# Reordering the prelude across the DMA queue, Pool, Scalar and Vector engines, with a second tanh buffer for the Pool-side convolution units

A Trainium2 kernel in raw Bass, reviewed for correctness before it was run.

## The reference

~~~python
import numpy as np
import jax
import jax.numpy as jnp
def _softmax(x, axis=-1):
    return jax.nn.softmax(x, axis=axis)
def _gelu(x):
    return jax.nn.gelu(x, approximate=True)
def _silu(x):
    return jax.nn.silu(x)
def _sigmoid(x):
    return jax.nn.sigmoid(x)
def _layernorm(x, axis=-1, eps=1e-05):
    m = jnp.mean(x, axis=axis, keepdims=True)
    v = jnp.var(x, axis=axis, keepdims=True)
    return (x - m) / jnp.sqrt(v + eps)
def _scatter_add(tgt, idx, src, axis=0):
    return tgt.at[idx].add(src)
def _segment_sum(src, seg, n):
    return jax.ops.segment_sum(src, seg, n)
kernel_name = 'mk_sandwich_d1_jaxref_r8_547120'
def setup_inputs(seed: int=0):
    np.random.seed(seed)
    _w = jnp.asarray
    def _L0_attn_setup():
        import jax, jax.numpy as jnp
        import numpy as np
        H = 128
        P = 64
        G = 8
        N = 128
        CS = 128
        K = 4
        DIM = 512
        INTER = H * P
        CONV_DIM = INTER + 2 * G * N
        EPS = 1e-05
        def segment_sum(x):
            T = x.shape[-1]
            x = jnp.repeat(x[..., None], T, axis=-1)
            x = jnp.where(jnp.tril(jnp.ones((T, T), dtype=bool), -1), x, 0.0)
            s = jnp.cumsum(x, axis=-2)
            return jnp.where(jnp.tril(jnp.ones((T, T), dtype=bool), 0), s, -jnp.inf)
        key = jax.random.key(seed)
        ks = jax.random.split(key, 8)
        Bz, L = (1, 256)
        return {'hidden_states': jax.random.normal(ks[0], (Bz, L, DIM), jnp.float32), 'in_proj_w': jax.random.normal(ks[1], (INTER + CONV_DIM + H, DIM), jnp.float32) * 0.02, 'conv_w': jax.random.normal(ks[2], (CONV_DIM, 1, K), jnp.float32) * 0.2, 'conv_b': jnp.zeros((CONV_DIM,), jnp.float32), 'dt_bias': jnp.log(jnp.exp(jnp.linspace(0.001, 0.1, H)) - 1.0).astype(jnp.float32), 'A_log': jnp.log(jax.random.uniform(ks[3], (H,), jnp.float32, 1.0, 16.0)), 'D': jnp.ones((H,), jnp.float32), 'norm_w': jnp.ones((INTER,), jnp.float32), 'out_proj_w': jax.random.normal(ks[4], (DIM, INTER), jnp.float32) * 0.02}
    _L0_attn_in = _L0_attn_setup()
    def _L0_ffn_setup():
        import jax, jax.numpy as jnp
        import numpy as np
        HIDDEN = 512
        INTER = 1376
        def _ternary_quantize(w):
            scale = jnp.mean(jnp.abs(w))
            return jnp.clip(jnp.round(w / scale), -1.0, 1.0) * scale
        key = jax.random.key(seed)
        kx, kg, ku, kd = jax.random.split(key, 4)
        x = jax.random.normal(kx, (2, 256, HIDDEN), dtype=jnp.float32)
        w_gate = _ternary_quantize(jax.random.normal(kg, (INTER, HIDDEN), dtype=jnp.float32) * 0.02)
        w_up = _ternary_quantize(jax.random.normal(ku, (INTER, HIDDEN), dtype=jnp.float32) * 0.02)
        w_down = _ternary_quantize(jax.random.normal(kd, (HIDDEN, INTER), dtype=jnp.float32) * 0.02)
        return {'x': x, 'w_gate': w_gate, 'w_up': w_up, 'w_down': w_down}
    _L0_ffn_in = _L0_ffn_setup()
    _d = {'L0_attn_hidden_states': _L0_attn_in['hidden_states'], 'L0_attn_in_proj_w': _L0_attn_in['in_proj_w'], 'L0_attn_conv_w': _L0_attn_in['conv_w'], 'L0_attn_conv_b': _L0_attn_in['conv_b'], 'L0_attn_dt_bias': _L0_attn_in['dt_bias'], 'L0_attn_A_log': _L0_attn_in['A_log'], 'L0_attn_D': _L0_attn_in['D'], 'L0_attn_norm_w': _L0_attn_in['norm_w'], 'L0_attn_out_proj_w': _L0_attn_in['out_proj_w'], 'L0_ffn_w_gate': _L0_ffn_in['w_gate'], 'L0_ffn_w_up': _L0_ffn_in['w_up'], 'L0_ffn_w_down': _L0_ffn_in['w_down']}
    _x0 = _d['L0_attn_hidden_states']
    _d['L0_attn_hidden_states'] = jax.random.normal(jax.random.fold_in(jax.random.key(seed), 1), (1, 1024, 512), dtype=_x0.dtype)
    del _x0
    return _d
def reference(L0_attn_hidden_states, L0_attn_in_proj_w, L0_attn_conv_w, L0_attn_conv_b, L0_attn_dt_bias, L0_attn_A_log, L0_attn_D, L0_attn_norm_w, L0_attn_out_proj_w, L0_ffn_w_gate, L0_ffn_w_up, L0_ffn_w_down):
    def _L0_attn_ref(hidden_states, in_proj_w, conv_w, conv_b, dt_bias, A_log, D, norm_w, out_proj_w):
        import jax, jax.numpy as jnp
        import numpy as np
        H = 128
        P = 64
        G = 8
        N = 128
        CS = 128
        K = 4
        DIM = 512
        INTER = H * P
        CONV_DIM = INTER + 2 * G * N
        EPS = 1e-05
        def segment_sum(x):
            T = x.shape[-1]
            x = jnp.repeat(x[..., None], T, axis=-1)
            x = jnp.where(jnp.tril(jnp.ones((T, T), dtype=bool), -1), x, 0.0)
            s = jnp.cumsum(x, axis=-2)
            return jnp.where(jnp.tril(jnp.ones((T, T), dtype=bool), 0), s, -jnp.inf)
        Bz, L, _ = hidden_states.shape
        proj = hidden_states @ in_proj_w.T
        gate = proj[..., :INTER]
        hBC = proj[..., INTER:INTER + CONV_DIM]
        dt = proj[..., INTER + CONV_DIM:]
        xc = jnp.transpose(hBC, (0, 2, 1))
        xc = jax.lax.conv_general_dilated(xc, conv_w, (1,), [(K - 1, 0)], dimension_numbers=('NCH', 'OIH', 'NCH'), feature_group_count=CONV_DIM) + conv_b[None, :, None]
        hBC = jax.nn.silu(jnp.transpose(xc, (0, 2, 1)))
        x = hBC[..., :INTER].reshape(Bz, L, H, P)
        Bm = hBC[..., INTER:INTER + G * N].reshape(Bz, L, G, N)
        Cm = hBC[..., INTER + G * N:].reshape(Bz, L, G, N)
        Bm = jnp.repeat(Bm, H // G, axis=2)
        Cm = jnp.repeat(Cm, H // G, axis=2)
        dt = jax.nn.softplus(dt + dt_bias)
        A = -jnp.exp(A_log)
        D_residual = D[None, None, :, None] * x
        A_dt = A[None, None, :] * dt
        x_dt = x * dt[..., None]
        Cn = L // CS
        Ac = jnp.transpose(A_dt.reshape(Bz, Cn, CS, H), (0, 3, 1, 2))
        xch = x_dt.reshape(Bz, Cn, CS, H, P)
        Bch = Bm.reshape(Bz, Cn, CS, H, N)
        Cch = Cm.reshape(Bz, Cn, CS, H, N)
        A_cumsum = jnp.cumsum(Ac, axis=-1)
        Lmat = jnp.exp(segment_sum(Ac))
        Gm = jnp.einsum('bclhn,bcshn->bclsh', Cch, Bch)
        M = Gm * jnp.transpose(Lmat, (0, 2, 3, 4, 1))
        Y_diag = jnp.einsum('bclsh,bcshp->bclhp', M, xch)
        decay_states = jnp.exp(A_cumsum[..., -1:] - A_cumsum)
        B_decay = Bch * jnp.transpose(decay_states, (0, 2, 3, 1))[..., None]
        states = jnp.einsum('bclhn,bclhp->bchpn', B_decay, xch)
        states_cat = jnp.concatenate([jnp.zeros_like(states[:, :1]), states], axis=1)
        A_last = jnp.pad(A_cumsum[..., -1], ((0, 0), (0, 0), (1, 0)))
        decay_chunk = jnp.exp(segment_sum(A_last))
        new_states = jnp.einsum('bhij,bjhpn->bihpn', decay_chunk, states_cat)
        states = new_states[:, :-1]
        state_decay = jnp.transpose(jnp.exp(A_cumsum), (0, 2, 3, 1))
        Y_off = jnp.einsum('bclhn,bchpn->bclhp', Cch, states) * state_decay[..., None]
        y = (Y_diag + Y_off).reshape(Bz, L, H, P) + D_residual
        y = y.reshape(Bz, L, INTER)
        var = jnp.mean(jnp.square(y), axis=-1, keepdims=True)
        y = y * jax.lax.rsqrt(var + EPS) * norm_w
        y = y * jax.nn.silu(gate)
        return y @ out_proj_w.T
    def _L0_ffn_ref(x, w_gate, w_up, w_down):
        import jax, jax.numpy as jnp
        import numpy as np
        HIDDEN = 512
        INTER = 1376
        def _ternary_quantize(w):
            scale = jnp.mean(jnp.abs(w))
            return jnp.clip(jnp.round(w / scale), -1.0, 1.0) * scale
        xf = x.astype(jnp.float32) / 128.0
        gate = jnp.einsum('bsh,ih->bsi', xf, w_gate)
        up = jnp.einsum('bsh,ih->bsi', xf, w_up)
        inter = jax.nn.silu(gate) * up
        inter_q = jnp.trunc(jnp.clip(inter * 128.0, -128.0, 127.0)).astype(jnp.int8)
        down = jnp.einsum('bsi,hi->bsh', inter_q.astype(jnp.float32), w_down)
        out = jnp.trunc(jnp.clip(down * 128.0, -128.0, 127.0)).astype(jnp.int8)
        return out
    x = L0_attn_hidden_states
    x = x + _layernorm(_L0_attn_ref(_layernorm(x, axis=-1), L0_attn_in_proj_w, L0_attn_conv_w, L0_attn_conv_b, L0_attn_dt_bias, L0_attn_A_log, L0_attn_D, L0_attn_norm_w, L0_attn_out_proj_w), axis=-1)
    x = x + _layernorm(_L0_ffn_ref(_layernorm(x, axis=-1), L0_ffn_w_gate, L0_ffn_w_up, L0_ffn_w_down), axis=-1)
    return x
_drawn_inputs = setup_inputs
def setup_inputs(seed=0):
    import zlib
    import numpy as np
    out = dict(_drawn_inputs(seed))
    spreads = {'L0_attn_conv_b': (0.0, 0.1), 'L0_attn_D': (1.0, 0.2), 'L0_attn_norm_w': (1.0, 0.2)}
    factors = {}
    for name, (base, spread) in spreads.items():
        noise = np.random.default_rng([zlib.crc32(name.encode()), seed]).standard_normal(out[name].shape)
        drawn = base * np.exp(spread * noise) if base else spread * noise
        out[name] = jnp.asarray(drawn.astype(out[name].dtype))
    for name, factor in factors.items():
        out[name] = (out[name] * factor).astype(out[name].dtype)
    return out
~~~

## The kernel before

This version passed the check below.

Parts that the change does not touch are left out, as marked.

~~~python
from contextlib import ExitStack
import numpy as np
import concourse.bass as bass
from concourse import mybir
from concourse.alu_op_type import AluOpType as ALU
F32 = mybir.dt.float32
F32R = mybir.dt.float32r
ACT = mybir.ActivationFunctionType
TOK = 1024
DIM = 512
KT = DIM // 128
HEADS, HEAD_P, GROUPS, STATE = 128, 64, 8, 128
INTER = HEADS * HEAD_P
CHUNK = 128
NCH = TOK // CHUNK
HSTEPS = 2 * GROUPS
HH = HEADS // HSTEPS
HC = HH * HEAD_P
XT = HC // 128
SLOTS = HSTEPS * NCH
CONV_TILES = (INTER + 2 * GROUPS * STATE) // 128
DT_TILE = CONV_TILES
FF = 1376
FT = (FF + 127) // 128
FFN_TILE = DT_TILE + 1
LN_EPS = 1e-5
RMS_EPS = 1e-5
BIG = -1.0e30
LOG1P = (0.81093022, -0.288527112, 0.132609004, -0.0676876083, 0.0366354813,
         -0.0205715984, 0.0115760967, -0.00674296332, 0.0052534578, -0.00325637847)
ROUND = float(2 ** 23)
PRE = 7
POOL_UNITS = 2
UNIT_SLOTS = [0, 1, 3, 4, 6]
def build(nc, x, w_unit, w_gate, w_out, conv_wb, dt_bias, a_log, d_skip, w_down, out):
    acs_d = nc.dram_tensor("acs_scratch", (NCH, HEADS, CHUNK), F32, kind="Internal").ap()
    last_d = nc.dram_tensor("last_scratch", (1, NCH * HEADS), F32, kind="Internal").ap()
    tabs_d = nc.dram_tensor("tables_scratch", (HSTEPS, 128, 4 * NCH * HH), F32, kind="Internal").ap()
    e_last_d = nc.dram_tensor("chunk_decay_scratch", (HSTEPS, 128, NCH * HH), F32, kind="Internal").ap()
    outer = ExitStack()
    with outer:
# ... lines 42 to 50 left out
        sem = {n: outer.enter_context(nc.semaphore(n)) for n in names}
        def sb(stack, name, shape, dt=F32):
            return stack.enter_context(nc.sbuf_tensor(name, shape, dt))
# ... lines 54 to 72 left out
        psum = outer.enter_context(nc.psum_tensor("psum", [128, 8, 512], F32))
# ... lines 74 to 76 left out
def mamba(nc, sem, sb, o):
# ... lines 78 to 91 left out
    with inner:
# ... lines 93 to 124 left out
        last_bc = abc[1][:, :, :].rearrange("p h l -> p (h l)").rearrange("p (c h) -> p c h", c=NCH)
        tab_stage = xch[1][:, :, :].rearrange("p a n -> p (a n)").rearrange(
            "p (s k c h) -> p s k c h", s=HSTEPS, k=4, c=NCH)
        by_step = "p c (s h) -> p s c h"
        e_stage = bc_next[:, 0, :].rearrange("p (s c h) -> p s c h", s=HSTEPS, c=NCH)
        dts = bc_next[:, 1, :].rearrange("p (c h) -> p c h", c=NCH)
        acs_t = lm[1][:, :, :].rearrange("p h l -> p (h l)").rearrange("p (c h) -> p c h", c=NCH)
        p_dt = psum[:, 2:4, :].rearrange("p b n -> p (b n)").rearrange("p (c h) -> p c h", c=NCH)
        p_acs = psum[:, 4:6, :].rearrange("p b n -> p (b n)").rearrange("p (c h) -> p c h", c=NCH)
        prod_b = psum[:, 6:8, :].rearrange("p b n -> p (b n)")
        def pre_prod(u):
            return prod if u % 2 == 0 else prod_b
        tap_terms = [[xch[1][:, i, :] for i in range(3)], [bc[:, 0, :], bc[:, 1, :], xch[1][:, 3, :]]]
        COPIED = POOL_UNITS + 1
        prod_copy = acc[:, 0:2, :].rearrange("p b n -> p (b n)")
        pool_th = acc[:, 2:4, :].rearrange("p b n -> p (b n)")
        def conv_in(u):
            return prod_copy if u == COPIED else pre_prod(u)
        def conv_no(no):
            return no - 1 - POOL_UNITS
        def heads(ap):
            return ap.rearrange("p (h c) -> p h c", h=HH)
        def per_head(ap):
            return ap.unsqueeze(2).to_broadcast([128, HH, HEAD_P])
        def unit_no(g, half, i):
            return PRE + 10 * g + 5 * half + i
        def unit_tile(g, half, i):
            hs = 2 * g + half
            if i < XT:
                return (hs + 1) * XT + i
            return HSTEPS * XT + GROUPS * half + g + 1
# ... lines 156 to 159 left out
        PRE_TILES = [DT_TILE, 0, 1, 2, 3, HSTEPS * XT, HSTEPS * XT + GROUPS]
        PRE_DST = [None] + [xch[0][:, i, :] for i in range(XT)] + [bc[:, 0, :], bc[:, 1, :]]
# ... lines 162 to 174 left out
        LAST_UNIT = unit_no(GROUPS - 1, 0, XT - 1)
# ... lines 176 to 195 left out
        def _(sp):
            def load_unit(no, tile):
                place = unit_raw_of(no)[0]
                sp.dma_start(raws[place], w_unit[tile, :, :, :]).then_inc(sem[f"unit_in{place}"], 16)
            def load_abc(par, c, h0):
                src = acs_d[c, bass.ds(h0, HH), :].rearrange("h l -> (h l)").partition_broadcast(128)
                sp.dma_start(abc[par][:, :, :].rearrange("p h l -> p (h l)"), src).then_inc(sem[f"abc_in{par}"], 16)
# ... lines 203 to 213 left out
            load_unit(1, PRE_TILES[1])
            sp.dma_start(hcol[:, 0:1], dt_bias.rearrange("(h a) -> h a", a=1)).then_inc(sem["small_in"], 16)
            sp.dma_start(hcol[:, 1:2], a_log.rearrange("(h a) -> h a", a=1)).then_inc(sem["small_in"], 16)
            sp.dma_start(cw[:, :, :], conv_wb).then_inc(sem["cw_in"], 16)
            sp.dma_start(raw[:, 0:KT * HC], w_gate[0, :, :]).then_inc(sem["raw_in"], 16)
            for u in range(2, PRE):
                sp.wait_ge(sem["unit_l"], u - 1)
                load_unit(u, PRE_TILES[u])
            sp.wait_ge(sem["scan"], NCH)
            sp.dma_start(acs_d.rearrange("c h l -> h c l"), cum).then_inc(sem["acs_out"], 16)
            sp.wait_ge(sem["nacs"], 1)
            sp.dma_start(last_d, acs_t[127:128, :, :].rearrange("p c h -> p (c h)")).then_inc(sem["last_out"], 16)
            sp.wait_ge(sem["last_out"], 16)
            sp.dma_start(abc[1][:, :, :].rearrange("p h l -> p (h l)"),
                         last_d[0, :].partition_broadcast(128)).then_inc(sem["last_in"], 16)
            for u in range(PRE, PRE + 2):
                sp.wait_ge(sem["unit_l"], u - 1)
                load_unit(u, unit_tile(0, 0, u - PRE))
            sp.wait_ge(sem["gate_l"], KT)
            sp.dma_start(raw[:, :], w_out[0, :, :]).then_inc(sem["raw_in"], 16)
            sp.wait_ge(sem["dtdec"], 1)
            sp.dma_start(tabs_d.rearrange("s p n -> p s n"),
                         xch[1][:, :, :].rearrange("p a n -> p (a n)").rearrange("p (s n) -> p s n", s=HSTEPS)
                         ).then_inc(sem["tabs_out"], 16)
            sp.wait_ge(sem["acs_out"], 16)
            sp.wait_ge(sem["dtacs_t"], 2)
            load_abc(0, 0, 0)
            sp.wait_ge(sem["e_last"], 1)
            sp.dma_start(e_last_d.rearrange("s p n -> p s n"),
                         bc_next[:, 0, :].rearrange("p (s n) -> p s n", s=HSTEPS)).then_inc(sem["tabs_out"], 16)
            load_abc(1, 1, 0)
            sp.wait_ge(sem["tabs_out"], 32)
            load_tabs(0, 0)
            def group(g, first, last):
                for half in range(2):
                    for c in range(NCH):
                        n = 16 * g + 8 * half + c
                        hs = 2 * g + half
                        more = not (last and half)
                        if last and half == 1 and c == 0:
                            sp.wait_ge(sem["xtr"], n)
                            sp.dma_start(x1, x.rearrange("(c p) d -> p c d", p=128)).then_inc(sem["f_x"], 16)
                        if last and half == 1 and c in (0, 1):
                            sp.wait_ge(sem["unit_l"], LAST_UNIT + 1 + c)
                            load_unit(LAST_UNIT + 1 + c, FFN_TILE + c)
                        if c == 1 and more:
                            if not (first and half == 0):
                                sp.wait_ge(sem["y"], n - 1)
                            load_tabs(1 - half, hs + 1)
                            sp.wait_ge(sem["out_l"], XT * (hs + 1))
                            sp.dma_start(raw[:, 0:KT * HC], w_gate[hs + 1, :, :]).then_inc(sem["raw_in"], 16)
                        if c == 6 and more:
                            sp.wait_ge(sem["gate_l"], KT * (hs + 2))
                            sp.dma_start(raw[:, :], w_out[hs + 1, :, :]).then_inc(sem["raw_in"], 16)
                        if c < 6 or more:
                            sp.wait_ge(sem["lmat"], n + 1)
# ... lines 270 to 279 left out
        def _(pool):
# ... lines 281 to 283 left out
            pool.affine_select(out=ident[:, :], in_=ident[:, :], compare_op=ALU.not_equal, fill=1.0, base=0,
                               pattern=[[-1, 128]], channel_multiplier=1).then_inc(sem["ident_ready"], 1)
            def low(dst, src, high, done):
                pool.tensor_tensor(dst, src, high.bitcast(F32), ALU.subtract).then_inc(sem[done], 1)
            def unit_low(no, buf, prelude):
                pool.wait_ge(sem["unit_h"], no + 1)
                if prelude is None or prelude >= 2:
# ... lines 291 to 295 left out
            def carry_wait():
                pool.sem_inc(sem["waited"], 1)
            def out_scale(hs):
                pool.wait_ge(sem["raw_in"], 16 * (2 * hs + 2))
                carry_wait()
                for i in range(XT):
                    tile = raw[:, i * DIM:(i + 1) * DIM]
                    pool.tensor_scalar(tile, tile, raw[:, XT * DIM + i:XT * DIM + i + 1], 0.5,
                                       ALU.mult, ALU.mult).then_inc(sem["out_scaled"], 1)
            def out_low(hs):
                for i in range(XT):
                    pool.wait_ge(sem["out_h"], XT * hs + i + 1)
                    low(out_wl[:, i, :], raw[:, i * DIM:(i + 1) * DIM], out_wh[:, i, :], "out_l")
            def finish_pool(c):
                for k, ready, done, src, dst in ((c - 2, "f_veps", "f_rstd", veps, rstd), (c - 3, "f_veps1", "f_rstd1", veps2, rstd2)):
                    if 0 <= k < NCH:
                        pool.wait_ge(sem[ready], k + 1)
                        pool.tensor_tensor(dst[:, k:k + 1], src[:, k:k + 1], mhalf[:, k:k + 1], ALU.pow).then_inc(sem[done], 1)
            def mask(n, c, filled):
                pool.wait_ge(sem[f"abc_in{c % 2}"], 16 * filled)
                carry_wait()
                a = abc[c % 2][:, :, :]
                pool.affine_select(out=a, in_=a, compare_op=ALU.is_ge, fill=BIG, base=0,
                                   pattern=[[0, HH], [1, CHUNK]], channel_multiplier=-1).then_inc(sem["masked"], 1)
            pool.wait_ge(sem["mhalf"], 1)
            for i in range(2):
                hx = slice(i * NCH // 2, (i + 1) * NCH // 2)
                pool.wait_ge(sem["eps_var"], i + 1)
                pool.tensor_tensor(rstd[:, hx], veps[:, hx], mhalf[:, hx], ALU.pow).then_inc(sem["rstd"], 1)
            unit_low(0, 0, 0)
            unit_low(1, 1, 1)
            unit_low(2, 0, 2)
            unit_low(3, 1, 3)
            for u in range(1, 1 + POOL_UNITS):
                dst = PRE_DST[u]
                for j in (1, 2, 3):
                    pool.wait_ge(sem["p_tap0"], 4 * u)
                    if j > 1:
                        pool.wait_ge(sem["p_tap"], 3 * (u - 1) + j - 1)
                    pool.tensor_tensor(dst[:, j:TOK], dst[:, j:TOK], tap_terms[u - 1][j - 1][:, 0:TOK - j],
                                       ALU.add).then_inc(sem["p_tap"], 1)
                unit_low(u + 3, (u + 3) % 2, u + 3)
                pool.wait_ge(sem["p_tanh"], 2 * u)
                pool.tensor_tensor(dst, pool_th, dst, ALU.mult).then_inc(sem["p_done"], 1)
            unit_low(6, 0, 6)
            for k in range(KT):
                gate_low(0, 0, k)
            unit_low(PRE, PRE % 2, None)
            mask(0, 0, 1)
            out_scale(0)
            def group(g, first, last):
                for half in range(2):
                    for c in range(NCH):
                        n = 16 * g + 8 * half + c
                        hs = 2 * g + half
                        start = first and half == 0 and c == 0
                        tb = tabs[half]
                        if last and half == 1:
                            finish_pool(c)
                        pool.wait_ge(sem["xtok"], n + 1)
                        if c == 0:
                            pool.wait_ge(sem[f"tab_in{half}"], 48 * (g + 1))
                        if c < NCH - 1:
                            if not start:
                                pool.wait_ge(sem["states"], 7 * hs + c)
                            pool.tensor_tensor(heads(xdec[:, :]), heads(xtok[:, :]), per_head(tb[:, 2, c, :]),
                                               ALU.mult).then_inc(sem["xdec"], 1)
                        if not start:
                            pool.wait_ge(sem["ydiag"], n)
                        pool.tensor_tensor(heads(xdt[:, :]), heads(xtok[:, :]),
                                           per_head(tb[:, 3, c, :]), ALU.mult).then_inc(sem["xdt"], 1)
                        if not start:
                            skip_added(pool, hs - 1 if c == 0 else hs, n - 1, (c - 1) % NCH)
                        else:
                            pool.wait_ge(sem["unit_l"], PRE + 1)
                        pool.tensor_tensor(heads(xskip[:, :]), heads(xtok[:, :]), per_head(dskip[half][:, :]),
                                           ALU.mult).then_inc(sem["xskip"], 1)
                        more = not (last and half)
                        if c < NCH - 1 or more:
                            mask(n + 1, (c + 1) % 2, 8 * g + (8 * half + c + 1) // 2 + 1)
                        s = split_in(c, half, last)
                        if s is not None:
                            gs, hf = norm_half(g, s[0])
                            unit_low(unit_no(gs, hf, s[1]), unit_buf(hf, s[1]), None)
                        if last and half == 1 and c in (1, 3):
                            u = LAST_UNIT + 1 + c // 2
                            unit_low(u, u % 2, None)
                        if c == 0:
                            out_low(hs)
                        if 2 <= c < 2 + KT and more:
                            gate_low(hs + 1, 1 - half, c - 2)
                        if c == 7 and more:
                            out_scale(hs + 1)
            groups(pool, group)
            for c in range(NCH, NCH + 3):
                finish_pool(c)
            pool.wait_ge(sem["waited"], SLOTS + HSTEPS)
        @block.scalar
        def _(act):
            def unit_high(no, buf, early):
                place, filled = unit_raw_of(no)
                act.wait_ge(sem[f"unit_in{place}"], 16 * filled)
                if not early:
                    act.wait_ge(sem["unit_ready"], no - 1)
                act.activation(unit_wh[buf][:, :, :], raws[place], ACT.Copy).then_inc(sem["unit_h"], 1)
            def tap0(no, w, dst, prod=prod, done="tap0"):
                act.wait_ge(sem["unit_ready"], no + 1)
                act.activation(dst, prod, ACT.Identity, bias=w[:, 4:5], scale=w[:, 3:4]).then_inc(sem[done], 1)
            def tanh_unit(k, dst):
                act.wait_ge(sem["tap"], 3 * (k + 1))
                if not (isinstance(k, int) and k == 0):
                    act.wait_ge(sem["unit_done"], k)
                act.activation(th_u[:, :], dst, ACT.Tanh).then_inc(sem["tanh_u"], 1)
            def gate_high(hs, par, k):
                act.wait_ge(sem["raw_in"], 16 * (2 * hs + 1))
                act.activation(gate_wh[par][:, k, :], raw[:, k * HC:(k + 1) * HC], ACT.Copy).then_inc(sem["gate_h"], 1)
            def out_high(hs):
                for i in range(XT):
                    act.wait_ge(sem["out_scaled"], XT * hs + i + 1)
                    act.activation(out_wh[:, i, :], raw[:, i * DIM:(i + 1) * DIM], ACT.Copy).then_inc(sem["out_h"], 1)
            def decays(n, c, half, g):
                act.wait_ge(sem["masked"], n + 1)
# ... lines 418 to 422 left out
            def tok_copies(n):
                act.wait_ge(sem["xtr"], n + 1)
                act.activation(xtok[:, :], p_tr, ACT.Copy).then_inc(sem["xtok"], 1)
                act.wait_ge(sem["bg"], n + 1)
                act.activation(gb[:, :, :].rearrange("p a n -> p (a n)"), p_bg, ACT.Copy).then_inc(sem["gb"], 1)
            def z_high(m):
                act.wait_ge(sem["ztr"], m + 1)
                act.activation(zt_h[:, :, :].rearrange("p a n -> p (a n)"), p_tr, ACT.Copy).then_inc(sem["zh"], 1)
            def finish_act(c):
                k = c - 4
                if 0 <= k < NCH:
                    act.wait_ge(sem["f_xnt"], k + 1)
                    act.activation(xt_h[:, :, k * CHUNK:(k + 1) * CHUNK],
                                   psum[:, k % 2, :].rearrange("p (k n) -> p k n", k=KT), ACT.Copy).then_inc(sem["f_xth"], 1)
            def square(m):
                act.wait_ge(sem["z"], m + 1)
# ... lines 439 to 441 left out
            for c in range(NCH):
                act.wait_ge(sem["xn_t"], c + 1)
                act.activation(xt_h[:, :, c * CHUNK:(c + 1) * CHUNK],
                               psum[:, 2 + c % 4, :].rearrange("p (k n) -> p k n", k=KT), ACT.Copy).then_inc(sem["xt_h"], 1)
            act.wait_ge(sem["small_in"], 32)
            act.activation(hcol[:, 2:3], hcol[:, 1:2], ACT.Exp).then_inc(sem["neg_a"], 1)
            for k in range(KT):
                gate_high(0, 0, k)
            act.wait_ge(sem["unit_ready"], 1)
            act.activation(soft, p_prod3, ACT.Identity, bias=hcol[:, 0:1]).then_inc(sem["dt_lin"], 1)
            act.wait_ge(sem["dt_lin"], 1)
            act.activation(a_dt, soft, ACT.Abs).then_inc(sem["dt_abs"], 1)
            act.wait_ge(sem["dt_abs"], 1)
            act.activation(a_dt, a_dt, ACT.Exp, scale=-1.0).then_inc(sem["dt_exp"], 1)
            unit_high(2, 0, False)
            unit_high(3, 1, False)
            def pre_tap0(u):
                act.wait_ge(sem["cw_half"], 1)
                w = cw[:, PRE_TILES[u], :]
                if u <= POOL_UNITS:
                    act.wait_ge(sem["unit_ready"], u + 1)
                    for j in (1, 2, 3):
                        act.activation(tap_terms[u - 1][j - 1], pre_prod(u), ACT.Copy, scale=w[:, 3 - j:4 - j]).then_inc(sem["p_tap0"], 1)
                if u == COPIED:
                    act.wait_ge(sem["unit_ready"], u + 1)
                    act.activation(prod_copy, pre_prod(u), ACT.Copy)
                tap0(u, w, PRE_DST[u], pre_prod(u), "p_tap0" if u <= POOL_UNITS else "tap0")
            def pool_tanh(u):
                act.wait_ge(sem["p_tap"], 3 * u)
                if u > 1:
                    act.wait_ge(sem["p_done"], u - 1)
                act.activation(pool_th, PRE_DST[u], ACT.Tanh).then_inc(sem["p_tanh"], 1)
                act.wait_ge(sem["p_tanh"], 2 * u - 1)
                act.activation(pool_th, pool_th, ACT.Copy, bias=1.0).then_inc(sem["p_tanh"], 1)
            pre_tap0(1)
            unit_high(4, 0, False)
            pre_tap0(2)
            pool_tanh(1)
            unit_high(5, 1, False)
            pre_tap0(3)
            unit_high(6, 0, False)
            pre_tap0(4)
            pool_tanh(2)
            tanh_unit(conv_no(3), PRE_DST[3])
            act.wait_ge(sem["nacs"], 1)
            act.activation(tab_stage[:, :, 1, :, :], acs_t.rearrange(by_step, s=HSTEPS), ACT.Exp).then_inc(sem["e_tab"], 1)
            pre_tap0(5)
            tanh_unit(conv_no(4), PRE_DST[4])
            act.wait_ge(sem["decay_in"], 1)
            act.activation(acs_t, acs_t, ACT.Exp).then_inc(sem["decay"], 1)
            act.activation(e_stage, last_bc.rearrange(by_step, s=HSTEPS), ACT.Exp).then_inc(sem["e_last"], 1)
            tanh_unit(conv_no(5), PRE_DST[5])
            unit_high(PRE, PRE % 2, False)
            pre_tap0(6)
            tanh_unit(conv_no(6), PRE_DST[6])
            act.wait_ge(sem["dtacs_t"], 2)
            decays(0, 0, 0, 0)
            tok_copies(0)
            def group(g, first, last):
                for half in range(2):
                    for c in range(NCH):
                        n = 16 * g + 8 * half + c
                        hs = 2 * g + half
                        start = first and half == 0 and c == 0
                        more = not (last and half)
                        unit = UNIT_SLOTS.index(c) if c in UNIT_SLOTS and UNIT_SLOTS.index(c) < units(half, last) else None
                        s = split_in(c, half, last)
                        if s is not None:
                            gs, hf = norm_half(g, s[0])
# ... lines 511 to 526 left out
                        if not start:
                            if not (first and half == 0 and c == 1):
                                act.wait_ge(sem["outp"], n - 1)
                            z_high(n - 1)
                        act.wait_ge(sem["gate_ready"], n + 1)
                        if not start:
                            act.wait_ge(sem["ztr"], n)
                        act.activation(zg[:, :], p_gate, ACT.Tanh, scale=0.5).then_inc(sem["gate_tanh"], 1)
                        if 2 <= c < 2 + KT and more:
                            gate_high(hs + 1, 1 - half, c - 2)
                        if unit is not None:
                            tanh_unit(conv_no(no), unit_dst(half, unit))
                        if c < NCH - 1 or more:
                            g2, h2 = norm_half(g, half + (c + 1) // NCH)
                            if not start:
                                act.wait_ge(sem["ydiag"], n)
                            decays(n + 1, (c + 1) % NCH, h2 % 2, g2)
                        if c == 0:
                            if not start:
                                act.wait_ge(sem["outp"], n)
                            out_high(hs)
                        if last and half == 1:
                            finish_act(c)
                        if c < NCH - 1 or more:
                            act.wait_ge(sem["xskip"], n + 1)
                            act.wait_ge(sem["mmat"], n + 1)
                            tok_copies(n + 1)
            groups(act, group)
            square(SLOTS - 1)
            act.wait_ge(sem["outp"], SLOTS - 1)
            z_high(SLOTS - 1)
            for c in range(NCH, NCH + 4):
                finish_act(c)
        @block.vector
        def _(dve):
            def taps(k, w, dst, which, prod=prod):
                for j in which:
                    dve.wait_ge(sem["tap0"], k + 1) if j == 1 else dve.wait_ge(sem["tap"], 3 * k + j - 1)
                    dve.scalar_tensor_tensor(dst[:, j:TOK], prod[:, 0:TOK - j], w[:, 3 - j:4 - j], dst[:, j:TOK],
                                             ALU.mult, ALU.add).then_inc(sem["tap"], 1)
            def silu(k, dst):
                dve.wait_ge(sem["tanh_u"], k + 1)
                dve.scalar_tensor_tensor(dst, th_u[:, :], 1.0, dst, ALU.add, ALU.mult).then_inc(sem["unit_done"], 1)
            def finish_y(m, c, hs, start):
                dve.wait_ge(sem["ydiag"], m + 1)
                if c == 0:
                    dve.wait_ge(sem["xskip"], m + 1)
                    if not start:
                        dve.wait_ge(sem["ysq"], m)
                    dve.tensor_tensor(y[:, :], p_ydiag, xskip[:, :], ALU.add).then_inc(sem["y"], 1)
                else:
                    dve.wait_ge(sem["y_sum"], 7 * hs + c)
                    dve.tensor_tensor(y[:, :], y[:, :], p_ydiag, ALU.add).then_inc(sem["y"], 1)
                dve.wait_ge(sem["y"], m + 1)
                dve.wait_ge(sem["gate_silu"], m + 1)
                dve.tensor_tensor(zg[:, :], y[:, :], zg[:, :], ALU.mult).then_inc(sem["z"], 1)
            def z_low(m):
                dve.wait_ge(sem["zh"], m + 1)
                dve.tensor_tensor(zt_l[:, :, :].rearrange("p a n -> p (a n)"), p_tr,
                                  zt_h[:, :, :].rearrange("p a n -> p (a n)").bitcast(F32), ALU.subtract).then_inc(sem["zl"], 1)
            def add_out(m, c, first_hs):
                dve.wait_ge(sem["outp"], m + 1)
                if first_hs:
                    dve.tensor_copy(acc[:, c, :], p_out).then_inc(sem["acc"], 1)
                else:
                    dve.tensor_tensor(acc[:, c, :], acc[:, c, :], p_out, ALU.add).then_inc(sem["acc"], 1)
            def finish_dve(c):
                k = c - 4
# ... lines 595 to 600 left out
                if 0 <= k < NCH:
# ... lines 602 to 604 left out
                    dve.tensor_scalar(bc_next[:, k % 2, 0:DIM], x1[:, k, :], mv2[:, k, 0:1], rstd2[:, k:k + 1],
                                      ALU.subtract, ALU.mult).then_inc(sem["f_xn"], 1)
                k = c - 2
                if 0 <= k < NCH:
                    dve.wait_ge(sem["f_rstd"], k + 1)
                    dve.tensor_scalar(acc[:, k, :], acc[:, k, :], mv[:, k, 0:1], rstd[:, k:k + 1],
                                      ALU.subtract, ALU.mult).then_inc(sem["f_mix"], 1)
                    dve.wait_ge(sem["f_mix"], k + 1)
                    if k == 0:
                        dve.wait_ge(sem["f_x"], 16)
                    dve.tensor_tensor(x1[:, k, :], x1[:, k, :], acc[:, k, :], ALU.add).then_inc(sem["f_x1"], 1)
                    dve.wait_ge(sem["f_x1"], k + 1)
                    dve.bn_stats(bn[:, k, :], x1[:, k, :]).then_inc(sem["f_stats1"], 1)
# ... lines 618 to 622 left out
                if 0 <= k < NCH:
# ... lines 624 to 629 left out
                    dve.tensor_scalar(ss[:, k:k + 1], ss[:, k:k + 1], LN_EPS / INTER, LN_EPS * RMS_EPS,
                                      ALU.mult, ALU.add).then_inc(sem["f_ss"], 1)
                    dve.wait_ge(sem["f_stats"], 2 * k + 1)
                    dve.bn_aggr(mv[:, k, :], bn[:, k, :]).then_inc(sem["f_stats"], 1)
                    dve.wait_ge(sem["f_stats"], 2 * k + 2)
                    dve.wait_ge(sem["f_ss"], 2 * k + 2)
                    dve.tensor_tensor(veps[:, k:k + 1], mv[:, k, 1:2], ss[:, k:k + 1], ALU.add).then_inc(sem["f_veps"], 1)
            for i in range(2):
                cs = range(i * NCH // 2, (i + 1) * NCH // 2)
# ... lines 639 to 647 left out
            for c in range(NCH):
# ... lines 649 to 652 left out
                dve.tensor_scalar(norm_buf[c % 4][:, :], xin[:, c, :], mv[:, c, 0:1], rstd[:, c:c + 1],
                                  ALU.subtract, ALU.mult).then_inc(sem["xn"], 1)
                if c >= 2:
                    xt_low(dve, c - 2)
            xt_low(dve, NCH - 2)
            xt_low(dve, NCH - 1)
            dve.wait_ge(sem["cw_in"], 16)
            dve.tensor_scalar(cw[:, :, :], cw[:, :, :], 0.5, None, ALU.mult).then_inc(sem["cw_half"], 1)
            u_half, series = abc[0][:, :, :], abc[1][:, :, :]
            def step(i):
# ... lines 663 to 671 left out
            step(dve.scalar_tensor_tensor(series, series, LOG1P[0], a_dt, ALU.add, ALU.mult))
            dve.scalar_tensor_tensor(soft, soft, 0.0, series, ALU.max, ALU.add).then_inc(sem["dt_soft"], 1)
            dve.wait_ge(sem["neg_a"], 1)
            dve.wait_ge(sem["dt_soft"], 1)
            dve.tensor_scalar(a_dt.rearrange("p h l -> p (h l)"), soft.rearrange("p h l -> p (h l)"), hcol[:, 2:3], -1.0,
                              ALU.mult, ALU.mult).then_inc(sem["dt_a"], 1)
            dve.memset(xdt[:, 0:CHUNK], 1.0).then_inc(sem["dt_a"], 1)
            dve.wait_ge(sem["dt_a"], 2)
            for c in range(NCH):
                dve.tensor_tensor_scan(cum[:, c, :], xdt[:, 0:CHUNK], a_dt[:, c, :], 0.0,
                                       ALU.mult, ALU.add).then_inc(sem["scan"], 1)
            def pre_taps(u):
                taps(conv_no(u), cw[:, PRE_TILES[u], :], PRE_DST[u], (1, 2, 3), conv_in(u))
            def pre_silu(u):
                silu(conv_no(u), PRE_DST[u])
            dve.wait_ge(sem["cw_half"], 1)
            pre_taps(3)
            dve.wait_ge(sem["dtacs_t"], 2)
            dve.tensor_copy(acs_t, p_acs).then_inc(sem["nacs"], 1)
            dve.tensor_copy(dts, p_dt).then_inc(sem["nacs"], 1)
            pre_silu(3)
            dve.wait_ge(sem["nacs"], 2)
            dve.wait_ge(sem["p_tap"], 3 * POOL_UNITS)
            dve.tensor_copy(tab_stage[:, :, 3, :, :], dts.rearrange(by_step, s=HSTEPS))
            dve.tensor_scalar(tab_stage[:, :, 0, :, :], acs_t.rearrange(by_step, s=HSTEPS), -1.0, None, ALU.mult
                              ).then_inc(sem["nacs"], 1)
            pre_taps(4)
            dve.wait_ge(sem["nacs"], 3)
            dve.wait_ge(sem["last_in"], 16)
            dve.wait_ge(sem["e_tab"], 1)
            dve.tensor_tensor(acs_t, last_bc, acs_t, ALU.subtract).then_inc(sem["decay_in"], 1)
            pre_silu(4)
            pre_taps(5)
            dve.wait_ge(sem["decay"], 1)
            dve.tensor_tensor(tab_stage[:, :, 2, :, :], acs_t.rearrange(by_step, s=HSTEPS),
                              dts.rearrange(by_step, s=HSTEPS), ALU.mult).then_inc(sem["dtdec"], 1)
            pre_silu(5)
            pre_taps(6)
            pre_silu(6)
            def group(g, first, last):
                for half in range(2):
                    for c in range(NCH):
                        n = 16 * g + 8 * half + c
                        hs = 2 * g + half
                        start = first and half == 0 and c == 0
                        unit = UNIT_SLOTS.index(c) if c in UNIT_SLOTS and UNIT_SLOTS.index(c) < units(half, last) else None
                        dve.wait_ge(sem["lmat"], n + 1)
                        dve.wait_ge(sem["gb"], n + 1)
                        dve.tensor_tensor(lm[c % 2][:, :, :], lm[c % 2][:, :, :],
                                          gb[:, 0, :].unsqueeze(1).to_broadcast([128, HH, CHUNK]), ALU.mult
                                          ).then_inc(sem["mmat"], 1)
                        if unit is not None:
# ... lines 724 to 726 left out
                        if not start:
                            if not (first and half == 0 and c == 1):
                                dve.wait_ge(sem["outp"], n - 1)
                            z_low(n - 1)
                        if c == 7 and half == 1 and not last:
                            dve.wait_ge(sem["bg"], n + 1)
                            dve.wait_ge(sem["yoff"], 7 * hs + 7)
                            dve.wait_ge(sem["unit_done"], conv_no(unit_no(g, 1, XT)) + 1)
                            dve.tensor_copy(bc[:, :, :].rearrange("p a n -> p (a n)"),
                                            bc_next[:, :, :].rearrange("p a n -> p (a n)")).then_inc(sem["bc_copied"], 1)
# ... lines 737 to 743 left out
                        if c > 0:
                            dve.wait_ge(sem["yoff"], 7 * hs + c)
                            dve.wait_ge(sem["ysq"], n)
                            dve.tensor_tensor(heads(y[:, :]), heads(p_yoff), per_head(tabs[half][:, 1, c, :]),
                                              ALU.mult).then_inc(sem["yoff_e"], 1)
                        if c < NCH - 1:
                            k = 7 * hs + c
# ... lines 751 to 761 left out
                        if c > 0:
                            dve.wait_ge(sem["xskip"], n + 1)
                            dve.wait_ge(sem["yoff_e"], 7 * hs + c)
                            dve.tensor_tensor(y[:, :], y[:, :], xskip[:, :], ALU.add).then_inc(sem["y_sum"], 1)
                        if 0 < c < NCH - 1:
                            dve.wait_ge(sem["states"], k + 1)
                            dve.wait_ge(sem["s_dec"], 6 * hs + c)
                            dve.tensor_tensor(state[:, :], state[:, :], p_state, ALU.add).then_inc(sem["s_new"], 1)
                        finish_y(n, c, hs, start)
                        if unit is not None:
# ... lines 772 to 933 left out
def ffn(nc, sb, o):
# ... lines 935 to 937 left out
    NEXT = PRE + 10 * (GROUPS - 1) + XT
    inner = ExitStack()
    with inner:
# ... lines 941 to 946 left out
        sem = {n: inner.enter_context(nc.semaphore(n)) for n in names}
# ... lines 948 to 958 left out
        UN = 2 * FT
# ... lines 960 to 1112 left out
def kernel(**inputs):
# ... lines 1114 to 1136 left out
    aps = [nc.dram_tensor(k, v.shape, F32, kind="ExternalInput").ap() for k, v in arrays.items()]
    out = nc.dram_tensor("out", (TOK, DIM), F32, kind="ExternalOutput").ap()
# ... lines 1139 to 1142 left out
~~~

## The change

The change shortens the stretch before the main slot loop. The two convolution units finished on Pool each get their own tanh buffer, so Scalar no longer waits for Pool's multiply between them, and Pool's tap additions are interleaved with the weight splits that feed TensorE. The first decay broadcast is loaded earlier. The first output-projection weight load, its scaling and its split move later, the scaling into slot 0, and the Scalar and Vector prelude steps are reordered so that the decay tables are staged sooner.

~~~diff
--- before.py
+++ after.py
@@ -136,9 +136,9 @@
             return prod if u % 2 == 0 else prod_b
         tap_terms = [[xch[1][:, i, :] for i in range(3)], [bc[:, 0, :], bc[:, 1, :], xch[1][:, 3, :]]]
         COPIED = POOL_UNITS + 1
         prod_copy = acc[:, 0:2, :].rearrange("p b n -> p (b n)")
-        pool_th = acc[:, 2:4, :].rearrange("p b n -> p (b n)")
+        pool_th = [acc[:, b:b + 2, :].rearrange("p b n -> p (b n)") for b in (2, 4)]
         def conv_in(u):
             return prod_copy if u == COPIED else pre_prod(u)
         def conv_no(no):
             return no - 1 - POOL_UNITS
@@ -225,26 +225,26 @@
             sp.dma_start(last_d, acs_t[127:128, :, :].rearrange("p c h -> p (c h)")).then_inc(sem["last_out"], 16)
             sp.wait_ge(sem["last_out"], 16)
             sp.dma_start(abc[1][:, :, :].rearrange("p h l -> p (h l)"),
                          last_d[0, :].partition_broadcast(128)).then_inc(sem["last_in"], 16)
+            sp.wait_ge(sem["acs_out"], 16)
+            sp.wait_ge(sem["dtacs_t"], 2)
+            load_abc(0, 0, 0)
             for u in range(PRE, PRE + 2):
                 sp.wait_ge(sem["unit_l"], u - 1)
                 load_unit(u, unit_tile(0, 0, u - PRE))
-            sp.wait_ge(sem["gate_l"], KT)
-            sp.dma_start(raw[:, :], w_out[0, :, :]).then_inc(sem["raw_in"], 16)
             sp.wait_ge(sem["dtdec"], 1)
             sp.dma_start(tabs_d.rearrange("s p n -> p s n"),
                          xch[1][:, :, :].rearrange("p a n -> p (a n)").rearrange("p (s n) -> p s n", s=HSTEPS)
                          ).then_inc(sem["tabs_out"], 16)
-            sp.wait_ge(sem["acs_out"], 16)
-            sp.wait_ge(sem["dtacs_t"], 2)
-            load_abc(0, 0, 0)
             sp.wait_ge(sem["e_last"], 1)
             sp.dma_start(e_last_d.rearrange("s p n -> p s n"),
                          bc_next[:, 0, :].rearrange("p (s n) -> p s n", s=HSTEPS)).then_inc(sem["tabs_out"], 16)
             load_abc(1, 1, 0)
             sp.wait_ge(sem["tabs_out"], 32)
             load_tabs(0, 0)
+            sp.wait_ge(sem["gate_l"], KT)
+            sp.dma_start(raw[:, :], w_out[0, :, :]).then_inc(sem["raw_in"], 16)
             def group(g, first, last):
                 for half in range(2):
                     for c in range(NCH):
                         n = 16 * g + 8 * half + c
@@ -325,25 +325,30 @@
             unit_low(0, 0, 0)
             unit_low(1, 1, 1)
             unit_low(2, 0, 2)
             unit_low(3, 1, 3)
-            for u in range(1, 1 + POOL_UNITS):
+            def add_tap(u, j):
                 dst = PRE_DST[u]
-                for j in (1, 2, 3):
-                    pool.wait_ge(sem["p_tap0"], 4 * u)
-                    if j > 1:
-                        pool.wait_ge(sem["p_tap"], 3 * (u - 1) + j - 1)
-                    pool.tensor_tensor(dst[:, j:TOK], dst[:, j:TOK], tap_terms[u - 1][j - 1][:, 0:TOK - j],
-                                       ALU.add).then_inc(sem["p_tap"], 1)
-                unit_low(u + 3, (u + 3) % 2, u + 3)
+                pool.wait_ge(sem["p_tap0"], 4 * u)
+                if j > 1:
+                    pool.wait_ge(sem["p_tap"], 3 * (u - 1) + j - 1)
+                pool.tensor_tensor(dst[:, j:TOK], dst[:, j:TOK], tap_terms[u - 1][j - 1][:, 0:TOK - j],
+                                   ALU.add).then_inc(sem["p_tap"], 1)
+            add_tap(1, 1)
+            add_tap(1, 2)
+            unit_low(4, 0, 4)
+            add_tap(1, 3)
+            unit_low(5, 1, 5)
+            for j in (1, 2, 3):
+                add_tap(2, j)
+            unit_low(6, 0, 6)
+            for u in (1, 2):
                 pool.wait_ge(sem["p_tanh"], 2 * u)
-                pool.tensor_tensor(dst, pool_th, dst, ALU.mult).then_inc(sem["p_done"], 1)
-            unit_low(6, 0, 6)
+                pool.tensor_tensor(PRE_DST[u], pool_th[u - 1], PRE_DST[u], ALU.mult).then_inc(sem["p_done"], 1)
+            unit_low(PRE, PRE % 2, None)
             for k in range(KT):
                 gate_low(0, 0, k)
-            unit_low(PRE, PRE % 2, None)
             mask(0, 0, 1)
-            out_scale(0)
             def group(g, first, last):
                 for half in range(2):
                     for c in range(NCH):
                         n = 16 * g + 8 * half + c
@@ -379,8 +384,10 @@
                             unit_low(unit_no(gs, hf, s[1]), unit_buf(hf, s[1]), None)
                         if last and half == 1 and c in (1, 3):
                             u = LAST_UNIT + 1 + c // 2
                             unit_low(u, u % 2, None)
+                        if start:
+                            out_scale(0)
                         if c == 0:
                             out_low(hs)
                         if 2 <= c < 2 + KT and more:
                             gate_low(hs + 1, 1 - half, c - 2)
@@ -467,33 +474,31 @@
                     act.activation(prod_copy, pre_prod(u), ACT.Copy)
                 tap0(u, w, PRE_DST[u], pre_prod(u), "p_tap0" if u <= POOL_UNITS else "tap0")
             def pool_tanh(u):
                 act.wait_ge(sem["p_tap"], 3 * u)
-                if u > 1:
-                    act.wait_ge(sem["p_done"], u - 1)
-                act.activation(pool_th, PRE_DST[u], ACT.Tanh).then_inc(sem["p_tanh"], 1)
+                act.activation(pool_th[u - 1], PRE_DST[u], ACT.Tanh).then_inc(sem["p_tanh"], 1)
                 act.wait_ge(sem["p_tanh"], 2 * u - 1)
-                act.activation(pool_th, pool_th, ACT.Copy, bias=1.0).then_inc(sem["p_tanh"], 1)
+                act.activation(pool_th[u - 1], pool_th[u - 1], ACT.Copy, bias=1.0).then_inc(sem["p_tanh"], 1)
             pre_tap0(1)
             unit_high(4, 0, False)
             pre_tap0(2)
-            pool_tanh(1)
             unit_high(5, 1, False)
             pre_tap0(3)
+            pool_tanh(1)
             unit_high(6, 0, False)
             pre_tap0(4)
-            pool_tanh(2)
             tanh_unit(conv_no(3), PRE_DST[3])
             act.wait_ge(sem["nacs"], 1)
             act.activation(tab_stage[:, :, 1, :, :], acs_t.rearrange(by_step, s=HSTEPS), ACT.Exp).then_inc(sem["e_tab"], 1)
+            pool_tanh(2)
+            unit_high(PRE, PRE % 2, False)
             pre_tap0(5)
-            tanh_unit(conv_no(4), PRE_DST[4])
             act.wait_ge(sem["decay_in"], 1)
             act.activation(acs_t, acs_t, ACT.Exp).then_inc(sem["decay"], 1)
+            tanh_unit(conv_no(4), PRE_DST[4])
             act.activation(e_stage, last_bc.rearrange(by_step, s=HSTEPS), ACT.Exp).then_inc(sem["e_last"], 1)
+            pre_tap0(6)
             tanh_unit(conv_no(5), PRE_DST[5])
-            unit_high(PRE, PRE % 2, False)
-            pre_tap0(6)
             tanh_unit(conv_no(6), PRE_DST[6])
             act.wait_ge(sem["dtacs_t"], 2)
             decays(0, 0, 0, 0)
             tok_copies(0)
@@ -540,18 +545,19 @@
                             g2, h2 = norm_half(g, half + (c + 1) // NCH)
                             if not start:
                                 act.wait_ge(sem["ydiag"], n)
                             decays(n + 1, (c + 1) % NCH, h2 % 2, g2)
-                        if c == 0:
-                            if not start:
-                                act.wait_ge(sem["outp"], n)
+                        if c == 0 and not start:
+                            act.wait_ge(sem["outp"], n)
                             out_high(hs)
                         if last and half == 1:
                             finish_act(c)
                         if c < NCH - 1 or more:
                             act.wait_ge(sem["xskip"], n + 1)
                             act.wait_ge(sem["mmat"], n + 1)
                             tok_copies(n + 1)
+                        if start:
+                            out_high(0)
             groups(act, group)
             square(SLOTS - 1)
             act.wait_ge(sem["outp"], SLOTS - 1)
             z_high(SLOTS - 1)
@@ -688,24 +694,24 @@
             pre_taps(3)
             dve.wait_ge(sem["dtacs_t"], 2)
             dve.tensor_copy(acs_t, p_acs).then_inc(sem["nacs"], 1)
             dve.tensor_copy(dts, p_dt).then_inc(sem["nacs"], 1)
-            pre_silu(3)
             dve.wait_ge(sem["nacs"], 2)
             dve.wait_ge(sem["p_tap"], 3 * POOL_UNITS)
             dve.tensor_copy(tab_stage[:, :, 3, :, :], dts.rearrange(by_step, s=HSTEPS))
             dve.tensor_scalar(tab_stage[:, :, 0, :, :], acs_t.rearrange(by_step, s=HSTEPS), -1.0, None, ALU.mult
                               ).then_inc(sem["nacs"], 1)
+            pre_silu(3)
             pre_taps(4)
             dve.wait_ge(sem["nacs"], 3)
             dve.wait_ge(sem["last_in"], 16)
             dve.wait_ge(sem["e_tab"], 1)
             dve.tensor_tensor(acs_t, last_bc, acs_t, ALU.subtract).then_inc(sem["decay_in"], 1)
             pre_silu(4)
-            pre_taps(5)
             dve.wait_ge(sem["decay"], 1)
             dve.tensor_tensor(tab_stage[:, :, 2, :, :], acs_t.rearrange(by_step, s=HSTEPS),
                               dts.rearrange(by_step, s=HSTEPS), ALU.mult).then_inc(sem["dtdec"], 1)
+            pre_taps(5)
             pre_silu(5)
             pre_taps(6)
             pre_silu(6)
             def group(g, first, last):
~~~

## The check

The check is the build for the chip, then a run in the instruction-level simulator with its race detector on. The run must end, and the outputs must be finite and agree with the reference within bounds. The ways it can end:

A. it passes
B. a data race: two accesses to the same memory (SBUF, PSUM or DRAM) that nothing orders, a PSUM bank conflict among them
C. a semaphore race: a wait that different increments can meet, or an increment or clear that is not ordered with a wait and can change what the wait sees
D. deadlock or hang: instructions wait on each other for ever, whether the build finds the cycle, the simulator stops, or the run times out
E. NaN or inf turns up in an output or on the way
F. wrong values: finite, but they differ from the reference by more than the check allows
G. a read of memory that was never written or still holds another tile's data, or an access out of bounds
H. the build refuses the kernel: no space, an operand or instruction that the hardware rules do not allow, or a check of the builder such as low-precision accumulation
I. the chip stops the program with an error

## The review, before the run

**Least trusted place: `tab_stage` over `tap_terms`.** `tab_stage` is a view of all of `xch[1]`. `tap_terms[0]` is `xch[1][:, 0..2, :]`, and `tap_terms[1]` is `[bc[:, 0, :], bc[:, 1, :], xch[1][:, 3, :]]`. Pool's `add_tap(2, 3)` therefore reads `xch[1][:, 3, 0:1021]`, flat columns 3072 to 4092. Scalar's `act.activation(tab_stage[:, :, 1, :, :], ...)` writes columns 256s+64 to 256s+127 for s = 0..15. For s = 12..15 these fall inside that row, so the bytes overlap.

Previously Scalar ran `pool_tanh(2)`, with its wait `p_tap` >= 6, before this Exp. That wait was what ordered the write after Pool's last tap. Now `pool_tanh(2)` follows the Exp.

Scalar's waits before the Exp, and how far each one reaches:
- `pool_tanh(1)` waits `p_tap` >= 3. This covers rows 0 to 2 only.
- `unit_high(6)` needs `unit_ready` >= 5 and its load, which needs `unit_l` >= 5. Pool's `unit_low(4)` comes before `add_tap(1, 3)`.
- `tanh_unit(conv_no(3), ...)` waits `tap` >= 3. These are Vector's `pre_taps(3)`, which do not involve Pool's taps.
- `nacs` >= 1 comes from `dve.tensor_copy(acs_t, p_acs)`. Vector's own `dve.wait_ge(sem["p_tap"], 3 * POOL_UNITS)` stands after that copy.
- `dtacs_t` comes from TensorE, whose code is not shown. Those transposes must precede unit 6's product, because unit 6 reuses unit 4's PSUM and Vector taps unit 4 only after waiting `dtacs_t`. Even if they follow unit 5, that needs only `unit_l` >= 6, and `unit_low(5)` precedes every `add_tap(2, j)`.

No path leads from `add_tap(2, 3)` to the Exp. The Trainium skill's "The Big Picture" page says the engines run in parallel and synchronise only through semaphores. Even if Pool usually finishes first, the read and the write are unordered. Vector's k = 3 and k = 0 table writes still wait for six taps, so only Scalar's write has lost its guard.

**Checked and found safe**
- `pre_tap0(5)` and `pre_tap0(6)` overwrite `bc`, the other `tap_terms[1]` rows. Both still follow `pool_tanh(2)`.
- `pool_th[0]` and `pool_th[1]` are acc rows 2:4 and 4:6, which are disjoint. Dropping the `p_done` wait is sound for them, and `2u - 1` and `2u` still match the `p_tanh` counts. Whether another prelude view uses rows 4:6 cannot be seen; nothing shown does.
- The early `load_abc(0, 0, 0)` keeps `acs_out` >= 16 and `dtacs_t` >= 2, and the SP queue has already waited for all scans.
- `load_abc(1, 1, 0)` still follows `e_last`, which follows `decay_in`, so both readers of `last_bc` are finished.
- The `w_out[0]` load still waits `gate_l` >= KT. `raw_in` still reaches 32 before `out_scale(0)`.
- `waited` still counts SLOTS masks and HSTEPS scales.
- `tabs_d` is stored after `dtdec`, which follows `e_tab` and Vector's table writes.

**Deadlock**
- `unit_low(PRE)` now precedes `gate_low`. It needs `unit_h` >= 8, whose load needs `unit_l` >= 6. None of that depends on `gate_l`.
- Vector's `pre_silu(4)` before the `decay` wait is fine, because Vector raises `decay_in` before `pre_silu(4)`, so Scalar can pass its `decay_in` wait and issue `decay` and `tanh_unit(conv_no(4), ...)`.
- Pool in slot 0 waits in `out_low(0)` for Scalar's `out_high(0)`, which now follows `tok_copies(1)`. That hangs only if TensorE waits `out_l` before `xtr` of slot 1. Scalar copies slot 0's z transpose in slot 1, so the first output product belongs to slot 1.

**Numerics.** The arithmetic, shapes and dtypes are unchanged. If the timing falls badly, unit 2 would take table values as tap terms.

Chances: A 7%, B 83%, C 2%, D 4%, E 1%, F 2%, G 1%, H 0%, I 0%.

Forecast: B.

## The result

The version failed with a data race.

~~~text
RaceCondition: Single-core race (core 0)
WRITE(xch1) without proper synchronization with prior op READ(xch1) which is Pool instruction #22, but this WRITE is only synchronized with Pool instructions through #18.
Prior Instruction I-572 :  PL TensorTensor wait:S[p_tap]>=5 out=[dt.float32@xch0_set+1027:[[4096, 128], [1, 1021]]] in=[dt.float32@xch0_set+1027:[[4096, 128], [1, 1021]], dt.float32@xch1_set+3072:[[4096, 128], [1, 1021]]] op=AluOpType.add  update:S[p_tap]++1
Current Instruction I-1670 : ACT Activation wait:S[nacs]>=1 out=[dt.float32@xch1_set+64:[[4096, 128], [256, 16], [1, 64]]] in=[dt.float32@lm1_set:[[1024, 128], [8, 16], [128, 8], [1, 8]], 0, 1, 0] func=ActivationFunctionType.Exp  update:S[e_tab]++1
~~~

## The repair

A later version passed the same check. Against the failing version:

~~~diff
--- before.py
+++ after.py
@@ -128,19 +128,20 @@
         by_step = "p c (s h) -> p s c h"
         e_stage = bc_next[:, 0, :].rearrange("p (s c h) -> p s c h", s=HSTEPS, c=NCH)
         dts = bc_next[:, 1, :].rearrange("p (c h) -> p c h", c=NCH)
         acs_t = lm[1][:, :, :].rearrange("p h l -> p (h l)").rearrange("p (c h) -> p c h", c=NCH)
         p_dt = psum[:, 2:4, :].rearrange("p b n -> p (b n)").rearrange("p (c h) -> p c h", c=NCH)
         p_acs = psum[:, 4:6, :].rearrange("p b n -> p (b n)").rearrange("p (c h) -> p c h", c=NCH)
         prod_b = psum[:, 6:8, :].rearrange("p b n -> p (b n)")
         def pre_prod(u):
             return prod if u % 2 == 0 else prod_b
-        tap_terms = [[xch[1][:, i, :] for i in range(3)], [bc[:, 0, :], bc[:, 1, :], xch[1][:, 3, :]]]
+        tap_terms = [[xch[1][:, i, :] for i in range(3)], [bc[:, 0, :], bc[:, 1, :],
+                                                               acc[:, 6:8, :].rearrange("p b n -> p (b n)")]]
         COPIED = POOL_UNITS + 1
         prod_copy = acc[:, 0:2, :].rearrange("p b n -> p (b n)")
         pool_th = [acc[:, b:b + 2, :].rearrange("p b n -> p (b n)") for b in (2, 4)]
         def conv_in(u):
             return prod_copy if u == COPIED else pre_prod(u)
         def conv_no(no):
             return no - 1 - POOL_UNITS
         def heads(ap):
             return ap.rearrange("p (h c) -> p h c", h=HH)
@@ -690,19 +691,19 @@
                 taps(conv_no(u), cw[:, PRE_TILES[u], :], PRE_DST[u], (1, 2, 3), conv_in(u))
             def pre_silu(u):
                 silu(conv_no(u), PRE_DST[u])
             dve.wait_ge(sem["cw_half"], 1)
             pre_taps(3)
             dve.wait_ge(sem["dtacs_t"], 2)
             dve.tensor_copy(acs_t, p_acs).then_inc(sem["nacs"], 1)
             dve.tensor_copy(dts, p_dt).then_inc(sem["nacs"], 1)
             dve.wait_ge(sem["nacs"], 2)
-            dve.wait_ge(sem["p_tap"], 3 * POOL_UNITS)
+            dve.wait_ge(sem["p_tap"], 3)
             dve.tensor_copy(tab_stage[:, :, 3, :, :], dts.rearrange(by_step, s=HSTEPS))
             dve.tensor_scalar(tab_stage[:, :, 0, :, :], acs_t.rearrange(by_step, s=HSTEPS), -1.0, None, ALU.mult
                               ).then_inc(sem["nacs"], 1)
             pre_silu(3)
             pre_taps(4)
             dve.wait_ge(sem["nacs"], 3)
             dve.wait_ge(sem["last_in"], 16)
             dve.wait_ge(sem["e_tab"], 1)
             dve.tensor_tensor(acs_t, last_bc, acs_t, ALU.subtract).then_inc(sem["decay_in"], 1)
~~~

## Which parts matter

Each of these was run through the same check:

- only the part of the repair at lines 137 to 137 (from `tap_terms = [[xch[1][:, i, :] for i in range(3)], [bc[:, 0, :], bc[:, `) of the failing version: passed the check
- only the part of the repair at lines 699 to 699 (from `dve.wait_ge(sem["p_tap"], 3 * POOL_UNITS)`) of the failing version: failed with a data race, as before

## Why

The fault is a lost ordering between Pool's last tap addition and Scalar's first decay-table write. Both touch row 3 of `xch[1]`.

**The overlap.** `tap_terms[1]` ends with `xch[1][:, 3, :]`. `add_tap(2, 3)` reads `tap_terms[1][2][:, 0:TOK - 3]`, which is flat columns 3072 to 4092 of `xch[1]`. Its `p_tap` wait is 3 * (2 - 1) + 3 - 1 = 5, and its output starts at 1024 + 3 = 1027 of `xch[0]`. These match the message: `wait:S[p_tap]>=5`, `xch0_set+1027`, `xch1_set+3072` with count 1021.

`tab_stage` views the whole of `xch[1]` with a step of 4 * 8 * 8 = 256 per head step and 64 per table. The Exp into `tab_stage[:, :, 1, :, :]` therefore writes columns 256s + 64 to 256s + 127, printed as `xch1_set+64` with `[256, 16], [1, 64]`. For s = 12 to 15 it writes 3136–3199, 3392–3455, 3648–3711 and 3904–3967. All of these lie inside the columns that Pool reads.

**The order that was lost.** Before the change, Scalar issued `pool_tanh(2)` ahead of this Exp. Its `act.wait_ge(sem["p_tap"], 3 * u)` demanded 6 increments, so all of unit 2's additions were finished. The change put `pool_tanh(2)` after the Exp. What remains ahead of it on `p_tap` is `pool_tanh(1)`, which waits for 3 and covers only unit 1's additions.

The wait attached to the Exp, `nacs` >= 1, does not help. Vector issues `dve.tensor_copy(acs_t, p_acs)` before its own `dve.wait_ge(sem["p_tap"], 3 * POOL_UNITS)`. The message says the write is synchronised with Pool only through #18, while the read is #22. If `unit_low(5)` counts as one instruction and separate waits are not counted, #18 is `add_tap(1, 3)`. Most of the body of `unit_low` is left out, so that numbering is a likely match and not a proof.

**The repair.** The replacement of `xch[1][:, 3, :]` in `tap_terms` by `acc[:, 6:8, :]` removes the race. It passed alone.

It is a cure. Unit 2 no longer reads `xch[1]` at all, and the three rows that unit 1 still reads are guarded by `pool_tanh(1)`, which stands earlier in Scalar's code than the Exp. The view has 2 * 512 = 1024 columns, the length of one term, and is disjoint from `prod_copy` (rows 0:2) and both `pool_th` buffers (rows 2:4 and 4:6).

The other line, which lowers Vector's wait from 6 to 3, has no part in the cure. Alone it failed with a data race. It relaxes a wait that the move makes stricter than needed, since of Pool's additions Vector's table writes now have to follow only unit 1's.

The rest of the failing change is in the repaired version as well: the second tanh buffer, the reordered DMA queue, and the later `out_scale(0)` and `out_high(0)`. That version passed, so none of these had to be undone; the later `pool_tanh(2)` stays as well.

Another fix would leave the buffers alone and put a wait of `p_tap` >= 6 on Scalar before the Exp. It would make Scalar wait for unit 2's additions ahead of the Exp again; not run.

The evidence does not settle whether the Exp ever overtook the addition in time. The tool reports a missing order and shows no wrong value.

## On a chip

It could do harm: nothing holds Scalar's Exp back until Pool has read row 3, so in bad timing the second convolution tile would add table values in place of part of its last tap term and give finite, wrong numbers. This rests on the code and on the Trainium skill's "The Big Picture" page, which says that the engines run in parallel and synchronise only through semaphores. Nothing shown says how the timing would fall on a chip.

## The review in hindsight

The review forecast B and named the exact pair: the read in `add_tap(2, 3)` and the Exp into `tab_stage[:, :, 1, :, :]`. Two steps decided it. The first was working out the flat columns, 3072 to 4092 against 256s + 64 to 256s + 127, which showed that two differently named views share bytes. The second was listing the waits that come before the Exp and asking how far into Pool's queue each one reaches, `nacs` included, with the remark that Vector's six-tap wait stands after the copy that raises `nacs`.

Its argument about `dtacs_t` was an inference over TensorE code that is left out. The tool's "only synchronized with Pool instructions through #18" agrees with it.

Its open point, whether another prelude view uses `acc` rows 4:6, is met as far as the check goes: the repaired version keeps both tanh buffers and passed. No real flaw shows.

## What to carry to other kernels

When an instruction that contains a wait is moved later in an engine's stream, list what that wait also protected for the instructions it now follows; here `pool_tanh(2)` was the only guard of an unrelated table write. Work out the flat byte ranges of every view over a scratch buffer, because `tab_stage` and `tap_terms` looked unrelated by name. As to a third engine's work, a wait on another engine's semaphore carries no more than what that engine had waited for before the instruction that increments it, so check on which side of the increment its own waits stand. Giving the temporary its own space can remove the dependency without restoring the stall.
